# A change to a kernel

A Trainium2 kernel in Tile for eight cores. Each change is traced through the code before it is run; then its result is given, and at the end why.

## The inputs

From the reference program:

~~~python
kernel_name = 'mk_seq_postln_d2_jaxref_r4_0cb0ba'
~~~

The reference program's inputs, by name, type and shape, before any split over the cores:

~~~text
L0_attn_x: bfloat16 [8, 512, 256]
L0_attn_Wqkv: bfloat16 [256, 768]
L0_attn_bqkv: bfloat16 [768]
L0_attn_Wout: bfloat16 [256, 256]
L0_attn_bout: bfloat16 [256]
L0_ffn_base_W: bfloat16 [256, 256]
L0_ffn_base_b: bfloat16 [256]
L0_ffn_shared_A: bfloat16 [16, 256]
L0_ffn_shared_B: bfloat16 [256, 16]
L0_ffn_routed_A: bfloat16 [6, 16, 256]
L0_ffn_routed_B: bfloat16 [6, 256, 16]
L0_ffn_router_W: bfloat16 [6, 256]
L0_ffn_router_b: bfloat16 [6]
L1_attn_w_qkv: bfloat16 [256, 768]
L1_attn_w_proj: bfloat16 [256, 256]
L1_attn_b_proj: bfloat16 [256]
L1_ffn_router_w: bfloat16 [256, 8]
L1_ffn_router_b: bfloat16 [8]
L1_ffn_sw1: bfloat16 [256, 512]
L1_ffn_sb1: bfloat16 [512]
L1_ffn_sw2: bfloat16 [512, 256]
L1_ffn_sb2: bfloat16 [256]
L1_ffn_rw1: bfloat16 [8, 256, 512]
L1_ffn_rb1: bfloat16 [8, 512]
L1_ffn_rw2: bfloat16 [8, 512, 256]
L1_ffn_rb2: bfloat16 [8, 256]
~~~

## The kernel

This version passes the check below. Lines that stand in the diff are not repeated here, as marked.

~~~python
import contextlib
import numpy as np
import ml_dtypes
import concourse.bass as bass
from concourse import mybir
BF = mybir.dt.bfloat16
F32 = mybir.dt.float32
U32 = mybir.dt.uint32
ACT = mybir.ActivationFunctionType
ALU = mybir.AluOpType
AX = mybir.AxisListType
PSUM = bass.MemoryType.PSUM
bf16 = ml_dtypes.bfloat16
def input_shard_spec():
    return {"L0_attn_x": (("core_a", "core_b", "hbm"), None, None)}
def _split3(v):
    v = np.asarray(v, np.float64)
    a = v.astype(bf16).astype(np.float64)
    b = (v - a).astype(bf16).astype(np.float64)
    c = (v - a - b).astype(bf16).astype(np.float64)
    return a, b, c
def _consts():
    start = 2.0 ** (-(2.0 ** -1))
    slopes = np.asarray([start ** i for i in range(16)], np.float32).astype(np.float64)
    pos = np.arange(512)
    mv = np.stack([pos % 128, pos // 128 * 128, np.ones(512), np.ones(512)])
    st = np.zeros((4, 2, 4, 4, 32))
    for g in range(4):
        for h in range(4):
            a = _split3(4.0 * slopes[4 * g + h])
            for r in range(3):
                st[0, 0, g, h, 16 + r] = 1.0
                st[1, 0, g, h, 19 + r] = 1.0
                st[2, 0, g, h, 22 + r] = a[r]
                st[2, 0, g, h, 25 + r] = a[r]
                st[2, 1, g, h, 16 + r] = -a[r]
                st[2, 1, g, h, 19 + r] = -a[r]
                st[0, 1, g, h, 22 + r] = 1.0
                st[1, 1, g, h, 25 + r] = 1.0
    i = np.arange(128)
    ed = np.exp(-slopes[None, :, None] * np.abs(i[:, None, None] - i[None, None, :]))
# ... lines 42 to 51 stand in the diff
    return mv, st, ed, one, sgn
def kernel(tc, ins, outs):
    nc = tc.nc
    out = outs[0]
    V, S, G, T, D = nc.vector, nc.scalar, nc.gpsimd, nc.tensor, nc.sync
    mv_n, st_n, ed_n, one_n, sg_n = _consts()
    tmv = nc.inline_tensor(mv_n.astype(bf16), name="c_mv")
    tst = nc.inline_tensor(st_n.astype(bf16), name="c_st")
    ted = nc.inline_tensor(ed_n.astype(bf16), name="c_ed")
    ton = nc.inline_tensor(one_n.astype(bf16), name="c_on")
    misc = np.zeros((128, 16), np.float32)
    misc[:, 0:8] = np.arange(8)[None]
    misc[:, 8:9] = sg_n
# ... lines 65 to 71 stand in the diff
        ps = stk.enter_context(tc.tile_pool(name="ps", bufs=2, space=PSUM))
        xin = ins["L0_attn_x"].rearrange("b (t p) d -> p (b t) d", p=128)
        xs = cp.tile([128, 4, 256], BF, name="xs")
        D.dma_start(out=xs[:], in_=xin)
# ... lines 76 to 85 stand in the diff
        D.dma_start(out=cst[0:3, :, :, :, 0:16], in_=tst[0:3, :, :, :, 0:16])
        D.dma_start(out=cst[3:4, :, :, :, 0:16],
                    in_=ins["L0_attn_bqkv"][0:512].rearrange("(o a g h r) -> o a g h r", o=1, a=2, g=4, h=4))
        cmv = cp.tile([4, 512], BF, name="cmv")
        S.dma_start(out=cmv[:], in_=tmv[:, :])
        ms = cp.tile([128, 16], F32, name="ms")
        S.dma_start(out=ms[:], in_=tms[:, :])
        iota8, sgn, mhalf, epst = ms[:, 0:8], ms[:, 8:9], ms[:, 9:10], ms[:, 10:11]
        bv = cp.tile([128, 256], BF, name="bv")
        D.dma_start(out=bv[:], in_=ins["L0_attn_bqkv"][512:768].partition_broadcast(128))
# ... lines 96 to 107 stand in the diff
        G.memset(ra[:], 0.0)
        D.dma_start(out=ra[0:6, :], in_=ins["L0_ffn_router_W"][:, :])
        D.dma_start(out=ra[8:24, :], in_=ins["L0_ffn_shared_A"][:, :])
        D.dma_start(out=ra[24:120, :], in_=ins["L0_ffn_routed_A"].rearrange("e r d -> (e r) d"))
        rb = cp.tile([128, 2, 7, 16], BF, name="rb")
        D.dma_start(out=rb[:, :, 0, :], in_=ins["L0_ffn_shared_B"].rearrange("(k p) r -> p k r", p=128))
        for k in range(2):
            D.dma_start(out=rb[:, k, 1:7, :],
# ... lines 116 to 127 stand in the diff
        D.dma_start(out=wpj[:], in_=ins["L1_attn_w_proj"].rearrange("(k p) n -> p k n", p=128))
        bp = cp.tile([128, 256], BF, name="bp")
        D.dma_start(out=bp[:], in_=ins["L1_attn_b_proj"][:].partition_broadcast(128))
        rtw = cp.tile([128, 2, 8], BF, name="rtw")
        D.dma_start(out=rtw[:], in_=ins["L1_ffn_router_w"].rearrange("(k p) n -> p k n", p=128))
        r1 = cp.tile([36, 128], BF, name="r1")
        D.dma_start(out=r1[0:32, :], in_=ins["L1_ffn_rb1"].rearrange("e (h p) -> (e h) p", p=128))
        D.dma_start(out=r1[32:36, :], in_=ins["L1_ffn_sb1"].rearrange("(h p) -> h p", p=128))
        r2 = cp.tile([9, 256], BF, name="r2")
        D.dma_start(out=r2[0:8, :], in_=ins["L1_ffn_rb2"][:, :])
        D.dma_start(out=r2[8:9, :], in_=ins["L1_ffn_sb2"][None, :])
        ew1 = cp.tile([128, 9, 2, 512], BF, name="ew1")
        ew2 = cp.tile([128, 9, 4, 256], BF, name="ew2")
        for e in range(9):
            a = ins["L1_ffn_rw1"][e] if e < 8 else ins["L1_ffn_sw1"]
            b = ins["L1_ffn_rw2"][e] if e < 8 else ins["L1_ffn_sw2"]
            D.dma_start(out=ew1[:, e], in_=a.rearrange("(k p) n -> p k n", p=128))
            D.dma_start(out=ew2[:, e], in_=b.rearrange("(k p) n -> p k n", p=128))
        wqp = cp.tile([128, 2, 2, 4, 4, 32], BF, name="wqp")
        V.memset(wqp[:].rearrange("p a k g h r -> p (a k g h r)").bitcast(U32), 0)
# ... lines 148 to 154 stand in the diff
            t = mt(tag)[:].bitcast(BF)
            o = 0
            m = srcs[0].shape[1]
            for s_ in srcs:
                kk = s_.shape[0]
                T.transpose(t[0:m, o:o + kk], s_, ident[0:kk, 0:kk])
                o += kk
            i_ = t[0:m, 0:o]
            if len(dst.shape) == 3:
                i_ = i_.rearrange("p (a b) -> p a b", a=dst.shape[1])
            ecopy(eng, out=dst, in_=i_)
        xT = cp.tile([128, 2, 512], BF, name="xT")
        for k in range(2):
            tp(xT[:, k, :], [xs[:, t, 128 * k:128 * k + 128] for t in range(4)], (V, S)[k], ("o", "m")[k])
        for a in (1, 0):
            for k in range(2):
                ecopy((V, G)[a], out=wqp[:, a, k, :, :, 0:16],
                      in_=wqkv[:, k, 256 * a:256 * a + 256].rearrange("p (g h r) -> p g h r", g=4, h=4))
        qa = [cp.tile([128, 512], BF, name=f"qa{g}") for g in range(4)]
        km = [cp.tile([128, 512], BF, name=f"km{g}") for g in range(4)]
        kp = [cp.tile([128, 512], BF, name=f"kp{g}") for g in range(4)]
        def qkproj(g, first=False):
            for a, dst in ((1, km[g]), (0, qa[g])):
                p_ = mt("o" if first else "m")
                for k in range(2):
                    T.matmul(p_[:], lhsT=wqp[:, a, k, g].rearrange("p h r -> p (h r)"), rhs=xT[:, k, :],
                             start=(k == 0), stop=False)
                T.matmul(p_[:], lhsT=cst[:, a, g].rearrange("p h r -> p (h r)"), rhs=cmv[:], start=False, stop=True)
                ecopy(S if (first and a == 0) else V, out=dst[:], in_=p_[:])
                if a:
                    (V if first else G).tensor_scalar(out=kp[g][:], in0=dst[:], scalar1=sgn, scalar2=None, op0=ALU.mult)
        def vproj(J):
            p_ = mt("m")
            for k in range(2):
                T.matmul(p_[:, 0:256], lhsT=xT[:, k, 128 * J:128 * J + 128], rhs=wqkv[:, k, 512:768],
                         start=(k == 0), stop=(k == 1))
            V.tensor_tensor(out=vaug[:, J, :, 0:16], in0=p_[:, 0:256].rearrange("p (h r) -> p h r", r=16),
                            in1=bv[:].rearrange("p (h r) -> p h r", r=16), op=ALU.add)
        w0 = cp.tile([128, 2, 256], BF, name="w0")
        ra_t = cp.tile([128, 2, 120], BF, name="ra_t")
        rb_t = cp.tile([112, 256], BF, name="rb_t")
        b1t = cp.tile([128, 36], F32, name="b1t")
        def prep_late():
            for k in range(2):
                tp(w0[:, k, :], [bw[:, o, 128 * k:128 * k + 128] for o in range(2)], V)
# ... lines 200 to 207 stand in the diff
            s_ = ps.tile([128, 2, 4, 128], F32, tag="s", name="s", bufs=2)
# ... lines 209 to 265 stand in the diff
            ix = wp.tile([128, 8], U32, tag="ix", name="ix")
            xf = wp.tile([128, 2], F32, tag="xf", name="xf")
            mk = wp.tile([128, 8], F32, tag="mk", name="mk")
            e_ = wp.tile([128, 8], F32, tag="e_", name="e_")
            em = wp.tile([128, 8], F32, tag="em", name="em")
            s_ = wp.tile([128, 2], F32, tag="ssum", name="ssum")
            V.max(out=m8[:], in_=lg)
            V.tensor_scalar(out=nm[:], in0=m8[:, 0:1], scalar1=-1.0, scalar2=None, op0=ALU.mult)
            S.activation(out=e_[:], in_=lg, func=ACT.Exp, bias=nm[:], accum_out=s_[:, 0:1])
            V.max_index(out=ix[:], in_max=m8[:], in_values=lg)
            V.tensor_copy(out=xf[:], in_=ix[:, 0:2])
            V.tensor_scalar(out=mk[:], in0=iota8, scalar1=xf[:, 0:1], scalar2=None, op0=ALU.is_equal)
            V.scalar_tensor_tensor(out=mk[:], in0=iota8, scalar=xf[:, 1:2], in1=mk[:], op0=ALU.is_equal, op1=ALU.add)
# ... lines 279 to 306 stand in the diff
            G.memset(w7[:, 0:1], 1.0)
            V.scalar_tensor_tensor(out=rv[:], in0=s_[:, 0:1], scalar=1e-6, in1=s_[:, 1:2], op0=ALU.mult, op1=ALU.add)
            V.reciprocal(out=rv[:], in_=rv[:])
            V.tensor_scalar(out=w7[:, 1:7], in0=em[:, 0:6], scalar1=rv[:], scalar2=None, op0=ALU.mult)
# ... lines 311 to 393 stand in the diff
            G.tensor_copy(out=wtb[t][:, 0:8], in_=wts[t][:, 0:8])
# ... lines 395 to 413 stand in the diff
                y_ = mt("o")
                for i, t in enumerate(ts):
                    for b in range(4):
                        T.matmul(y_[:, 256 * i:256 * i + 256], lhsT=h_[:, b, 128 * i:128 * i + 128], rhs=ew2[:, e, b, :],
                                 start=(b == 0), stop=(b == 3 and e < 8))
                    if e == 8:
                        T.matmul(y_[:, 256 * i:256 * i + 256], lhsT=wT[t][:], rhs=r2[:], start=False, stop=True)
                for i, t in enumerate(ts):
                    yi = y_[:, 256 * i:256 * i + 256]
                    if e < 8:
                        V.scalar_tensor_tensor(out=acc[t][:], in0=yi, scalar=wts[t][:, e:e + 1],
                                               in1=(x3 if e == 0 else acc)[t][:], op0=ALU.mult, op1=ALU.add)
                    else:
                        V.tensor_tensor(out=acc[t][:], in0=yi, in1=acc[t][:], op=ALU.add)
            first(0)
            for e in range(9):
                if e < 8:
                    first(e + 1)
                if e == 0 and hook:
                    hook()
                second(e)
                if e == 4:
# ... lines 436 to 482 stand in the diff
~~~

## The check

Each version is built for the chip and then run in the instruction-level simulator with its race detector on. The run must end, and the outputs must be finite and agree with the reference within bounds. A version can fail by a data race, a semaphore race, a deadlock, NaN or inf, wrong values, a read of memory that it has not written, or a refusal by the build. The simulator fills memory that was never written with NaN and refuses most reads of bytes that still belong to an earlier tile. Tile gives a tile its slot at its first write; tiles of one tag take their slots in the order in which the code first writes them, while other ready work may be reordered; a deadlock over slots is found when the kernel is built.

## Change 1, to the kernel above

~~~diff
--- before.py
+++ after.py
@@ -42,10 +42,7 @@
     ident = np.eye(128)
     bd = np.kron(np.eye(8), np.ones((16, 16)))
     bdc = np.kron(np.eye(8), np.ones((16, 1)))
-    dsel = np.zeros((128, 4, 32))
-    for g in range(4):
-        dsel[:, g, g::4] = 1.0
-    one = np.concatenate([ident, bd, bdc, dsel.reshape(128, 128)], 1)
+    one = np.concatenate([ident, bd, bdc], 1)
     sgn = np.ones((128, 1))
     for h in range(4):
         sgn[32 * h + 16:32 * h + 32] = -1.0
@@ -65,7 +62,6 @@
     misc[:, 9] = -0.5
     misc[:, 10] = 1e-5
     tms = nc.inline_tensor(misc, name="c_ms")
-    padr = nc.inline_tensor(np.full((1, 2), -1e30).astype(bf16), name="c_pad")
     with contextlib.ExitStack() as stk:
         cp = stk.enter_context(tc.tile_pool(name="cp", bufs=1))
         wp = stk.enter_context(tc.tile_pool(name="wp", bufs=3))
@@ -76,10 +72,9 @@
         wqkv = cp.tile([128, 2, 768], BF, name="wqkv")
         wv_ = ins["L0_attn_Wqkv"].rearrange("(k p) n -> p k n", p=128)
         S.dma_start(out=wqkv[:, :, 0:512], in_=wv_[:, :, 0:512])
-        on = cp.tile([128, 392], BF, name="on")
+        on = cp.tile([128, 264], BF, name="on")
         D.dma_start(out=on[:], in_=ton[:, :])
         ident, bdm, bdc = on[:, 0:128], on[:, 128:256], on[:, 256:264]
-        dsel = on[:, 264:392].rearrange("p (g c) -> p g c", g=4)
         S.dma_start(out=wqkv[:, :, 512:768], in_=wv_[:, :, 512:768])
         cst = cp.tile([4, 2, 4, 4, 32], BF, name="cst")
         D.dma_start(out=cst[:, :, :, :, 16:32], in_=tst[:, :, :, :, 16:32])
@@ -96,12 +91,10 @@
         ed = cp.tile([128, 16, 128], BF, name="ed")
         for g in range(4):
             D.dma_start(out=ed[:, 4 * g:4 * g + 4, :], in_=ted[:, 4 * g:4 * g + 4, :])
-        wo = cp.tile([128, 4, 256], BF, name="wo")
-        G.memset(wo[:], 0.0)
-        wov = ins["L0_attn_Wout"].rearrange("(g h r) d -> h r g d", g=4, h=4)
-        for h in range(4):
-            D.dma_start(out=wo[32 * h:32 * h + 16, :, :], in_=wov[h])
-        D.dma_start(out=wo[16:17, 0, :], in_=ins["L0_attn_bout"][None, :])
+        wo = cp.tile([128, 2, 256], BF, name="wo")
+        D.dma_start(out=wo[:], in_=ins["L0_attn_Wout"].rearrange("(k p) n -> p k n", p=128))
+        bo = cp.tile([128, 256], BF, name="bo")
+        D.dma_start(out=bo[:], in_=ins["L0_attn_bout"][:].partition_broadcast(128))
         bw = cp.tile([128, 2, 256], BF, name="bw")
         D.dma_start(out=bw[:], in_=ins["L0_ffn_base_W"].rearrange("(k p) n -> p k n", p=128))
         ra = cp.tile([128, 256], BF, name="ra")
@@ -116,12 +109,10 @@
                         in_=ins["L0_ffn_routed_B"][:, 128 * k:128 * k + 128, :].rearrange("e p r -> p e r"))
         bb = cp.tile([128, 256], BF, name="bb")
         D.dma_start(out=bb[:], in_=ins["L0_ffn_base_b"][:].partition_broadcast(128))
-        rbi = cp.tile([1, 16], BF, name="rbi")
-        D.dma_start(out=rbi[:, 0:6], in_=ins["L0_ffn_router_b"][None, :])
-        D.dma_start(out=rbi[:, 6:8], in_=padr[:, :])
-        D.dma_start(out=rbi[:, 8:16], in_=ins["L1_ffn_router_b"][None, :])
-        onr = cp.tile([1, 128], BF, name="onr")
-        G.memset(onr[:], 1.0)
+        rbi = cp.tile([128, 16], BF, name="rbi")
+        G.memset(rbi[:], -1e30)
+        D.dma_start(out=rbi[:, 0:6], in_=ins["L0_ffn_router_b"][:].partition_broadcast(128))
+        D.dma_start(out=rbi[:, 8:16], in_=ins["L1_ffn_router_b"][:].partition_broadcast(128))
         w1 = cp.tile([128, 2, 768], BF, name="w1")
         D.dma_start(out=w1[:], in_=ins["L1_attn_w_qkv"].rearrange("(k p) n -> p k n", p=128))
         wpj = cp.tile([128, 2, 256], BF, name="wpj")
@@ -148,7 +139,7 @@
         vaug = cp.tile([128, 4, 16, 32], BF, name="vaug")
         G.memset(vaug[:], 1.0)
         def mt(tag="m"):
-            return ps.tile([128, 512], F32, tag=tag, name="mt_" + tag, bufs={"m": 1, "o": 2, "d": 1}.get(tag, 2))
+            return ps.tile([128, 512], F32, tag=tag, name="mt_" + tag, bufs=2)
         def ecopy(eng, **kw):
             (eng.copy if eng is S else eng.tensor_copy)(**kw)
         def tp(dst, srcs, eng, tag="m"):
@@ -200,8 +191,9 @@
                 tp(ra_t[:, k, :], [ra[0:120, 128 * k:128 * k + 128]], V)
             tp(rb_t[:], [rb[:, k].rearrange("p e r -> p (e r)") for k in range(2)], V)
             tp(b1t[:], [r1[0:36, :]], V)
-        att = cp.tile([128, 4, 512], BF, name="att")
-        units = [(qq, g, pp) for qq in range(4) for g in range(4) for pp in range(2)]
+        attok = [cp.tile([128, 16, 16], BF, name=f"attok{t}") for t in range(4)]
+        dens = cp.tile([128, 4, 16], F32, name="dens")
+        units = [(qq, g, pp) for q0 in (0, 2) for g in range(4) for qq in (q0, q0 + 1) for pp in range(2)]
         ptiles, otiles = {}, {}
         def emit_s(u):
             qq, g, pp = u
@@ -209,57 +201,56 @@
             qs = slice(128 * qq, 128 * qq + 128)
             for J in range(4):
                 ks = slice(128 * J, 128 * J + 128)
+                n = 16 if J == qq else 32
+                kk = km if J <= qq else kp
                 for hh in range(2):
                     r = 32 * (2 * pp + hh)
-                    n = 16 if J == qq else 32
-                    kk = km if J <= qq else kp
                     T.matmul(s_[:, hh, J, :], lhsT=kk[g][r:r + n, ks], rhs=qa[g][r:r + n, qs], start=True, stop=True)
-            p_ = wp.tile([128, 2, 4, 128], BF, tag="p", name="p", bufs=4)
+            p_ = wp.tile([128, 2, 4, 128], BF, tag="p", name="p", bufs=6)
             S.activation(out=p_[:], in_=s_[:], func=ACT.Exp, scale=0.25)
             h0 = 4 * g + 2 * pp
-            eng = G if u != units[-1] else V
+            eng = G if u not in units[-3:] else V
             eng.tensor_tensor(out=p_[:, :, qq, :], in0=p_[:, :, qq, :], in1=ed[:, h0:h0 + 2, :], op=ALU.mult)
             ptiles[u] = p_
-        def emit_pv(u):
-            qq, g, pp = u
+        def emit_pv(qq, g):
             if qq not in otiles:
-                otiles[qq] = (mt("o"), mt("d"))
-            o_, d_ = otiles[qq]
-            p_ = ptiles.pop(u)
+                otiles[qq] = mt("o")
+            o_ = otiles[qq]
+            pp_ = [ptiles.pop((qq, g, pp)) for pp in range(2)]
             Js = [J for J in range(4) if J != qq] + [qq]
             for n, J in enumerate(Js):
-                for hh in range(2):
-                    h = 2 * pp + hh
+                for h in range(4):
                     T.matmul(o_[32 * h:32 * h + 32, 128 * g:128 * g + 128], lhsT=vaug[:, J, 4 * g + h, :],
-                             rhs=p_[:, hh, J, :], start=(n == 0), stop=(n == 3), tile_position=(0, 32 * h))
-            for n, J in enumerate(Js):
-                for hh in range(2):
-                    h = 2 * pp + hh
-                    T.matmul(d_[32 * h:32 * h + 32, 0:128], lhsT=dsel[:, g, :],
-                             rhs=p_[:, hh, J, :], start=(g == 0 and n == 0), stop=(g == 3 and n == 3),
-                             tile_position=(0, 32 * h))
-        def norm(qq):
-            o_, d_ = otiles.pop(qq)
-            rc = wp.tile([128, 128], F32, tag="rc", name="rc")
-            rbc = wp.tile([128, 4, 128], F32, tag="rbc", name="rbc")
-            V.reciprocal(out=rc[:], in_=d_[:, 0:128])
-            for g in range(4):
-                V.stream_shuffle(out=rbc[:, g, :], in_=rc[:], mask=[g] * 32)
-            V.tensor_tensor(out=att[:, :, 128 * qq:128 * qq + 128], in0=o_[:].rearrange("p (g q) -> p g q", g=4),
-                            in1=rbc[:], op=ALU.mult)
-        def layernorm(r_, dst, fast):
+                             rhs=pp_[h // 2][:, h % 2, J, :], start=(n == 0), stop=(n == 3), tile_position=(0, 32 * h))
+        def norm(qq, gp, fast):
+            o_ = otiles[qq]
+            oe = wp.tile([128, 256], BF, tag="oe", name="oe")
+            ecopy(S if fast else V, out=oe[:], in_=o_[:, 256 * gp:256 * gp + 256])
+            t_ = mt("m")[:].bitcast(BF)
+            for i in range(2):
+                T.transpose(t_[:, 128 * i:128 * i + 128], oe[:, 128 * i:128 * i + 128], ident)
+            tv = t_[:, 0:256].rearrange("p (h c) -> p h c", c=32)
+            rc = wp.tile([128, 8], F32, tag="rcn", name="rcn")
+            V.reciprocal(out=rc[:], in_=tv[:, :, 16])
+            V.tensor_tensor(out=attok[qq][:, 8 * gp:8 * gp + 8, :], in0=tv[:, :, 0:16],
+                            in1=rc[:].unsqueeze(2).broadcast_to([128, 8, 16]), op=ALU.mult)
+            V.tensor_copy(out=dens[:, qq, 8 * gp:8 * gp + 8], in_=tv[:, :, 16])
+        def stats(r_, shift=None):
             bs = wp.tile([128, 6], F32, tag="bs", name="bs")
             mv = wp.tile([128, 2], F32, tag="mv", name="mv")
-            rs = wp.tile([128, 1], F32, tag="rs", name="rs")
+            rs = wp.tile([128, 1], F32, tag="rs", name="rs", bufs=5)
             V.bn_stats(out=bs[:], in_=r_)
             V.bn_aggr(out=mv[:], in_=bs[:])
-            if fast:
-                S.activation(out=rs[:], in_=mv[:, 1:2], func=ACT.Ln, bias=epst)
-                S.activation(out=rs[:], in_=rs[:], func=ACT.Exp, scale=-0.5)
-            else:
-                G.tensor_tensor(out=rs[:], in0=mv[:, 1:2], in1=epst, op=ALU.add)
-                G.tensor_tensor(out=rs[:], in0=rs[:], in1=mhalf, op=ALU.pow)
+            V.tensor_scalar(out=rs[:], in0=mv[:, 1:2], scalar1=1e-5, scalar2=None, op0=ALU.add)
+            G.tensor_tensor(out=rs[:], in0=rs[:], in1=mhalf, op=ALU.pow)
+            return mv, rs
+        def layernorm(r_, dst):
+            mv, rs = stats(r_)
             V.tensor_scalar(out=dst, in0=r_, scalar1=mv[:, 0:1], scalar2=rs[:], op0=ALU.subtract, op1=ALU.mult)
+        def center(r_, dst):
+            mv, rs = stats(r_)
+            V.tensor_scalar(out=dst, in0=r_, scalar1=mv[:, 0:1], scalar2=None, op0=ALU.subtract)
+            return rs
         def top2(lg):
             m8 = wp.tile([128, 8], F32, tag="m8", name="m8")
             nm = wp.tile([128, 1], F32, tag="nm", name="nm")
@@ -279,28 +270,34 @@
             V.scalar_tensor_tensor(out=em[:], in0=e_[:], scalar=1.0, in1=mk[:], op0=ALU.mult, op1=ALU.mult,
                                    accum_out=s_[:, 1:2])
             return em, s_
-        def bigs(name):
-            return [cp.tile([128, 256], BF, name=f"{name}_{t}") for t in range(4)], \
-                   [cp.tile([128, 2, 128], BF, name=f"{name}T_{t}") for t in range(4)]
-        x1, x1T = bigs("x1")
-        x2, x2T = bigs("x2")
+        x2 = [cp.tile([128, 256], BF, name=f"x2_{t}") for t in range(4)]
         x3 = [cp.tile([128, 256], BF, name=f"x3_{t}") for t in range(4)]
         x3T = [cp.tile([128, 2, 256], BF, name=f"x3T_{h}") for h in range(2)]
+        xsb = cp.tile([128, 4, 256], F32, name="xsb")
+        x2b = [cp.tile([128, 256], F32, name=f"x2b_{t}") for t in range(4)]
+        kq = [cp.tile([128, 512], BF, name=f"kq{t}") for t in range(4)]
+        qT = [cp.tile([128, 2, 128], BF, name=f"qT{t}") for t in range(4)]
+        va = [cp.tile([128, 2, 129], BF, name=f"va{t}") for t in range(4)]
         def l0_tail(t, fast):
-            ts = slice(128 * t, 128 * t + 128)
-            tags = ["o", "s2", "m", "o"] if fast else ["m"] * 4
+            ev = S if fast else V
+            aT = wp.tile([128, 2, 128], BF, tag="aT", name="aT")
+            tp(aT[:], [attok[t][:, 8 * k:8 * k + 8, :].rearrange("p h c -> p (h c)") for k in range(2)], ev, "m")
             p_ = mt("m")
-            for g in range(4):
-                T.matmul(p_[:, 0:256], lhsT=att[:, g, ts], rhs=wo[:, g, :], start=(g == 0), stop=(g == 3))
+            for k in range(2):
+                T.matmul(p_[:, 0:256], lhsT=aT[:, k, :], rhs=wo[:, k, :], start=(k == 0), stop=(k == 1))
             rr = wp.tile([128, 256], F32, tag="rr", name="rr")
-            V.tensor_tensor(out=rr[:], in0=p_[:, 0:256], in1=xs[:, t, :], op=ALU.add)
-            layernorm(rr[:], x1[t][:], fast)
-            tp(x1T[t][:], [x1[t][:, 128 * k:128 * k + 128] for k in range(2)], V, "o" if fast else "m")
-            pr = mt("m")
-            for k in range(2):
-                T.matmul(pr[:, 0:120], lhsT=x1T[t][:, k, :], rhs=ra_t[:, k, :], start=(k == 0), stop=False)
-            T.matmul(pr[:, 0:8], lhsT=onr[:], rhs=rbi[:, 0:8], start=False, stop=True)
-            em, s_ = top2(pr[:, 0:8])
+            V.tensor_tensor(out=rr[:], in0=p_[:, 0:256], in1=xsb[:, t, :], op=ALU.add)
+            xc = wp.tile([128, 256], BF, tag="xc", name="xc")
+            rs = center(rr[:], xc[:])
+            xcT = wp.tile([128, 2, 128], BF, tag="xcT", name="xcT")
+            tp(xcT[:], [xc[:, 128 * k:128 * k + 128] for k in range(2)], ev, "m")
+            pr = mt("o" if fast else "m")
+            for k in range(2):
+                T.matmul(pr[:, 0:120], lhsT=xcT[:, k, :], rhs=ra_t[:, k, :], start=(k == 0), stop=(k == 1))
+            p2 = mt("m")
+            lg = wp.tile([128, 8], F32, tag="lg", name="lg")
+            V.scalar_tensor_tensor(out=lg[:], in0=pr[:, 0:8], scalar=rs[:], in1=rbi[:, 0:8], op0=ALU.mult, op1=ALU.add)
+            em, s_ = top2(lg[:])
             hs = wp.tile([128, 112], BF, tag="hs", name="hs")
             rv = wp.tile([128, 1], F32, tag="rv", name="rv")
             w7 = wp.tile([128, 7], F32, tag="w7", name="w7")
@@ -311,83 +308,97 @@
             V.tensor_tensor(out=hs[:].rearrange("p (e r) -> p e r", r=16),
                             in0=pr[:, 8:120].rearrange("p (e r) -> p e r", r=16),
                             in1=w7[:].unsqueeze(2).broadcast_to([128, 7, 16]), op=ALU.mult)
+            hT = wp.tile([112, 128], BF, tag="hT", name="hT")
+            tp(hT[:], [hs[:]], ev, "o" if fast else "m")
+            for k in range(2):
+                T.matmul(p2[:, 0:256], lhsT=xcT[:, k, :], rhs=w0[:, k, :], start=(k == 0), stop=False)
+            for k in range(2):
+                T.matmul(p2[:, 128 * k:128 * k + 128], lhsT=xcT[:, k, :], rhs=ident, start=False, stop=False)
+            T.matmul(p2[:, 0:256], lhsT=hT[:], rhs=rb_t[:], start=False, stop=True)
             r2_ = wp.tile([128, 256], F32, tag="rr", name="rr2")
-            G.tensor_tensor(out=r2_[:], in0=x1[t][:], in1=bb[:], op=ALU.add)
-            hT = wp.tile([112, 128], BF, tag="hT", name="hT")
-            tp(hT[:], [hs[:]], V, "o" if fast else "m")
-            p2 = mt("m")
-            for k in range(2):
-                T.matmul(p2[:, 0:256], lhsT=x1T[t][:, k, :], rhs=w0[:, k, :], start=(k == 0), stop=False)
-            T.matmul(p2[:, 0:256], lhsT=hT[:], rhs=rb_t[:], start=False, stop=True)
-            V.tensor_tensor(out=r2_[:], in0=p2[:, 0:256], in1=r2_[:], op=ALU.add)
-            layernorm(r2_[:], x2[t][:], fast)
-            tp(x2T[t][:], [x2[t][:, 128 * k:128 * k + 128] for k in range(2)], V, "o" if fast else "m")
-        kq = [cp.tile([128, 512], BF, name=f"kq{t}") for t in range(4)]
-        va = [cp.tile([128, 2, 129], BF, name=f"va{t}") for t in range(4)]
+            V.scalar_tensor_tensor(out=r2_[:], in0=p2[:, 0:256], scalar=rs[:], in1=bb[:], op0=ALU.mult, op1=ALU.add)
+            yc = wp.tile([128, 256], BF, tag="xc", name="yc")
+            rs2 = center(r2_[:], yc[:])
+            ycT = wp.tile([128, 2, 128], BF, tag="xcT", name="ycT")
+            tp(ycT[:], [yc[:, 128 * k:128 * k + 128] for k in range(2)], ev, "m")
+            pk = mt("m")
+            for k in range(2):
+                T.matmul(pk[:, 256:512], lhsT=ycT[:, k, :], rhs=w1[:, k, 256:512], start=(k == 0), stop=(k == 1))
+            pv = mt("o" if fast else "m")
+            for k in range(2):
+                T.matmul(pv[:, 0:256], lhsT=ycT[:, k, :], rhs=w1[:, k, 512:768], start=(k == 0), stop=(k == 1))
+            for k in range(2):
+                T.matmul(pk[:, 0:256], lhsT=ycT[:, k, :], rhs=w1[:, k, 0:256], start=(k == 0), stop=(k == 1))
+            a_ = wp.tile([128, 512], F32, tag="ea", name="ea")
+            b_ = wp.tile([128, 512], F32, tag="eb", name="eb")
+            for c in ((slice(256, 512), slice(0, 256)) if fast else (slice(0, 512),)):
+                V.tensor_scalar(out=a_[:, c], in0=pk[:, c], scalar1=rs2[:], scalar2=0.0, op0=ALU.mult, op1=ALU.min)
+                S.activation(out=b_[:, c], in_=a_[:, c], func=ACT.Exp)
+                if fast:
+                    S.activation(out=a_[:, c], in_=pk[:, c], func=ACT.Relu, scale=rs2[:])
+                else:
+                    V.tensor_scalar(out=a_[:, c], in0=pk[:, c], scalar1=rs2[:], scalar2=0.0, op0=ALU.mult, op1=ALU.max)
+                V.tensor_tensor(out=kq[t][:, c], in0=a_[:, c], in1=b_[:, c], op=ALU.add)
+                if c.start:
+                    V.tensor_scalar(out=va[t][:, :, 0:128], in0=pv[:, 0:256].rearrange("p (f c) -> p f c", f=2),
+                                    scalar1=rs2[:], scalar2=None, op0=ALU.mult)
+            if not fast:
+                V.tensor_scalar(out=va[t][:, :, 0:128], in0=pv[:, 0:256].rearrange("p (f c) -> p f c", f=2),
+                                scalar1=rs2[:], scalar2=None, op0=ALU.mult)
+            tp(qT[t][:], [kq[t][:, 128 * k:128 * k + 128] for k in range(2)], ev, "m")
+            G.tensor_scalar(out=x2b[t][:], in0=yc[:], scalar1=rs2[:], scalar2=None, op0=ALU.mult)
+            G.tensor_tensor(out=x2b[t][:], in0=x2b[t][:], in1=bp[:], op=ALU.add)
         for t in range(4):
             G.memset(va[t][:], 1.0)
-        def l1_kvq(t, fast):
-            p_ = mt("m")
-            for k in range(2):
-                T.matmul(p_[:, 0:256], lhsT=x2T[t][:, k, :], rhs=w1[:, k, 256:512], start=(k == 0), stop=(k == 1))
+        kvm = cp.tile([128, 2, 136], BF, name="kvm")
+        kvp = {}
+        def l1_kv(ts_, first, last):
+            if first:
+                kvp[0] = ps.tile([128, 2, 512], F32, tag="s", name="kvp", bufs=2)
+            p_ = kvp[0]
             for f in range(2):
-                for k in range(2):
-                    T.matmul(p_[:, 256 + 128 * f:384 + 128 * f], lhsT=w1[:, k, 128 * f:128 * f + 128],
-                             rhs=x2T[t][:, k, :], start=(k == 0), stop=(k == 1))
-            a_ = wp.tile([128, 512], F32, tag="ea", name="ea")
-            b_ = wp.tile([128, 512], F32, tag="eb", name="eb")
-            S.activation(out=a_[:], in_=p_[:], func=ACT.Relu, scale=-1.0)
-            S.activation(out=b_[:], in_=a_[:], func=ACT.Exp, scale=-1.0)
-            V.scalar_tensor_tensor(out=kq[t][:], in0=p_[:], scalar=0.0, in1=b_[:], op0=ALU.max, op1=ALU.add)
-            pv = mt("o" if fast else "m")
-            for k in range(2):
-                T.matmul(pv[:, 0:256], lhsT=x2T[t][:, k, :], rhs=w1[:, k, 512:768], start=(k == 0), stop=(k == 1))
-            V.tensor_copy(out=va[t][:, :, 0:128], in_=pv[:, 0:256].rearrange("p (f c) -> p f c", f=2))
-        kvm = cp.tile([128, 2, 136], BF, name="kvm")
-        def l1_kv():
-            for f in range(2):
-                p_ = mt(("o", "m")[f])
-                for t in range(4):
-                    T.matmul(p_[:, 0:129], lhsT=kq[t][:, 128 * f:128 * f + 128], rhs=va[t][:, f, :],
-                             start=(t == 0), stop=(t == 3))
-                V.tensor_scalar(out=kvm[:, f, 128:136], in0=bdc, scalar1=p_[:, 128:129], scalar2=None, op0=ALU.mult)
-                V.tensor_tensor(out=kvm[:, f, 0:128], in0=p_[:, 0:128], in1=bdm, op=ALU.mult)
+                for t in ts_:
+                    T.matmul(p_[:, f, 0:129], lhsT=kq[t][:, 256 + 128 * f:384 + 128 * f], rhs=va[t][:, f, :],
+                             start=(first and t == ts_[0]), stop=(last and t == ts_[-1]))
+            if last:
+                for f in range(2):
+                    V.tensor_scalar(out=kvm[:, f, 128:136], in0=bdc, scalar1=p_[:, f, 128:129], scalar2=None,
+                                    op0=ALU.mult)
+                    V.tensor_tensor(out=kvm[:, f, 0:128], in0=p_[:, f, 0:128], in1=bdm, op=ALU.mult)
         wts = [cp.tile([128, 9], F32, name=f"wts{t}") for t in range(4)]
         wtb = [cp.tile([128, 9], BF, name=f"wtb{t}") for t in range(4)]
         wT = [cp.tile([9, 128], BF, name=f"wT{t}") for t in range(4)]
         for t in range(4):
             G.memset(wtb[t][:], 1.0)
-        def l1_tail(t, fast=True):
-            yp = ps.tile([128, 2, 4, 128], F32, tag="s", name="yp", bufs=2)
+        def l1_tail(t):
+            yp = mt("o")
             for f in range(2):
-                T.matmul(yp[:, 0].rearrange("p a b -> p (a b)")[:, 136 * f:136 * f + 136], lhsT=kq[t][:, 256 + 128 * f:384 + 128 * f],
-                         rhs=kvm[:, f, :], start=True, stop=True)
-            ypv = yp[:, 0].rearrange("p a b -> p (a b)")[:, 0:272].rearrange("p (f c) -> p f c", f=2)
+                T.matmul(yp[:, 136 * f:136 * f + 136], lhsT=qT[t][:, f, :], rhs=kvm[:, f, :], start=True, stop=True)
+            ypv = yp[:, 0:272].rearrange("p (f c) -> p f c", f=2)
             rc = wp.tile([128, 2, 8], F32, tag="rcy", name="rcy")
             V.reciprocal(out=rc[:], in_=ypv[:, :, 128:136])
             y_ = wp.tile([128, 256], BF, tag="y_", name="y_")
-            for f in range(2):
-                V.tensor_tensor(out=y_[:, 128 * f:128 * f + 128].rearrange("p (h e) -> p h e", e=16),
-                                in0=ypv[:, f, 0:128].rearrange("p (h e) -> p h e", e=16),
-                                in1=rc[:, f].unsqueeze(2).broadcast_to([128, 8, 16]), op=ALU.mult)
+            V.tensor_tensor(out=y_[:].rearrange("p (f h e) -> p f h e", f=2, e=16),
+                            in0=ypv[:, :, 0:128].rearrange("p f (h e) -> p f h e", e=16),
+                            in1=rc[:].unsqueeze(3).broadcast_to([128, 2, 8, 16]), op=ALU.mult)
             yT = wp.tile([128, 2, 128], BF, tag="yT", name="yT")
-            tp(yT[:], [y_[:, 128 * k:128 * k + 128] for k in range(2)], S, "o")
+            tp(yT[:], [y_[:, 128 * k:128 * k + 128] for k in range(2)], S, "m")
+            p_ = mt("o")
+            for k in range(2):
+                T.matmul(p_[:, 0:256], lhsT=yT[:, k, :], rhs=wpj[:, k, :], start=(k == 0), stop=(k == 1))
             rr = wp.tile([128, 256], F32, tag="rr", name="rr3")
-            G.tensor_tensor(out=rr[:], in0=x2[t][:], in1=bp[:], op=ALU.add)
-            p_ = mt("o")
-            for k in range(2):
-                T.matmul(p_[:, 0:256], lhsT=yT[:, k, :], rhs=wpj[:, k, :], start=(k == 0), stop=(k == 1))
-            V.tensor_tensor(out=rr[:], in0=p_[:, 0:256], in1=rr[:], op=ALU.add)
-            layernorm(rr[:], x3[t][:], fast)
+            V.tensor_tensor(out=rr[:], in0=p_[:, 0:256], in1=x2b[t][:], op=ALU.add)
+            layernorm(rr[:], x3[t][:])
             tp(x3T[t // 2][:, :, 128 * (t % 2):128 * (t % 2) + 128],
                [x3[t][:, 128 * k:128 * k + 128] for k in range(2)], S, "m")
         def router1(t):
             xt = x3T[t // 2][:, :, 128 * (t % 2):128 * (t % 2) + 128]
-            pr = mt("d")
-            for k in range(2):
-                T.matmul(pr[:, 0:8], lhsT=xt[:, k, :], rhs=rtw[:, k, :], start=(k == 0), stop=False)
-            T.matmul(pr[:, 0:8], lhsT=onr[:], rhs=rbi[:, 8:16], start=False, stop=True)
-            em, s_ = top2(pr[:, 0:8])
+            pr = mt("o")
+            for k in range(2):
+                T.matmul(pr[:, 0:8], lhsT=xt[:, k, :], rhs=rtw[:, k, :], start=(k == 0), stop=(k == 1))
+            lg = wp.tile([128, 8], F32, tag="lg", name="lg1")
+            V.tensor_tensor(out=lg[:], in0=pr[:, 0:8], in1=rbi[:, 8:16], op=ALU.add)
+            em, s_ = top2(lg[:])
             rv = wp.tile([128, 1], F32, tag="rv", name="rv1")
             V.reciprocal(out=rv[:], in_=s_[:, 0:1])
             V.tensor_scalar(out=wts[t][:, 0:8], in0=em[:], scalar1=rv[:], scalar2=None, op0=ALU.mult)
@@ -395,19 +406,20 @@
         acc = [cp.tile([128, 256], F32, name=f"acc{t}") for t in range(4)]
         every = [cp.tile([128, 8, 256], BF, name=f"every{t}") for t in range(4)]
         fin = [cp.tile([128, 256], BF, name=f"fin{t}") for t in range(4)]
-        def moe(qh, hook=None):
-            ts = (2 * qh, 2 * qh + 1)
+        def moe(ts, hook=None):
+            nt = len(ts)
+            N = 128 * nt
+            xq = x3T[ts[0] // 2][:, :, 128 * (ts[0] % 2):128 * (ts[0] % 2) + N]
             hb = {}
             def first(e):
-                s_ = ps.tile([128, 2, 4, 128], F32, tag="s", name="sh", bufs=2)
-                s4 = s_[:].rearrange("p a b c -> p (a b c)").rearrange("p (b n) -> p b n", b=4)
-                h_ = wp.tile([128, 4, 256], BF, tag="h", name="h")
+                s_ = ps.tile([128, 4, N], F32, tag="s", name="sh", bufs=2)
+                h_ = wp.tile([128, 4, N], BF, tag="h", name="h")
                 for b in range(4):
                     for k in range(2):
-                        T.matmul(s4[:, b, :], lhsT=ew1[:, e, k, 128 * b:128 * b + 128],
-                                 rhs=x3T[qh][:, k, :], start=(k == 0), stop=(k == 1))
+                        T.matmul(s_[:, b, :], lhsT=ew1[:, e, k, 128 * b:128 * b + 128],
+                                 rhs=xq[:, k, :], start=(k == 0), stop=(k == 1))
                 for b in range(4):
-                    S.activation(out=h_[:, b, :], in_=s4[:, b, :], func=ACT.Gelu, bias=b1t[:, 4 * e + b:4 * e + b + 1])
+                    S.activation(out=h_[:, b, :], in_=s_[:, b, :], func=ACT.Gelu, bias=b1t[:, 4 * e + b:4 * e + b + 1])
                 hb[e] = h_
             def second(e):
                 h_ = hb.pop(e)
@@ -436,47 +448,46 @@
                     for t in ts:
                         tp(wT[t][:], [wtb[t][:]], V, "m")
             for t in ts:
-                layernorm(acc[t][:], fin[t][:], False)
+                layernorm(acc[t][:], fin[t][:])
         qkproj(0, True)
+        G.tensor_tensor(out=xsb[:], in0=xs[:], in1=bo[:].unsqueeze(1).broadcast_to([128, 4, 256]), op=ALU.add)
         pend = []
+        def pv_next():
+            qq, g = pend.pop(0)
+            emit_pv(qq, g)
+            if g % 2 == 1:
+                norm(qq, g // 2, qq == 3 and g == 3)
         for n, u in enumerate(units):
             emit_s(u)
-            if n < 4:
-                vproj(n)
-            if n in (0, 2, 4):
-                qkproj(n // 2 + 1)
-            pend.append(u)
-            if len(pend) > 1 and n >= 4:
-                while len(pend) > 1:
-                    v = pend.pop(0)
-                    emit_pv(v)
-                    if v[1] == 3 and v[2] == 1:
-                        norm(v[0])
-            if n == 8:
+            if n < 2:
+                vproj(2 * n)
+                vproj(2 * n + 1)
+            if n in (1, 5, 9):
+                qkproj(n // 4 + 1)
+            if n % 2 == 0 and n >= 4:
+                pv_next()
+            if n % 2 == 1:
+                pend.append(u[:2])
+            if n == 11:
                 prep_late()
-            if n in (11, 19, 27):
-                l0_tail(n // 8 - 1, False)
-                l1_kvq(n // 8 - 1, False)
-        emit_pv(pend.pop(0))
-        norm(3)
+            if n in (18, 23, 30):
+                l0_tail({18: 0, 23: 1, 30: 2}[n], False)
+        while pend:
+            pv_next()
+        l1_kv((0, 1, 2), True, False)
         l0_tail(3, True)
-        l1_kvq(3, True)
-        l1_kv()
-        l1_tail(0)
-        l1_tail(1)
-        router1(0)
-        router1(1)
-        l1_tail(2)
-        l1_tail(3)
-        router1(2)
-        router1(3)
+        l1_kv((3,), False, True)
+        for t in range(4):
+            l1_tail(t)
+        for t in range(4):
+            router1(t)
         ov = out.rearrange("r (t p) d -> p r t d", p=128)
         with tc.collective(replica_groups=[list(range(8))], shared_outs=[e[:] for e in every], sems=4) as cc:
-            for qh in range(2):
-                moe(qh)
-                for t in (2 * qh, 2 * qh + 1):
+            for ts in ((0, 1), (2,), (3,)):
+                moe(ts)
+                for t in ts:
                     cc.remote_dma_broadcast_einops(every[t][:], fin[t][:], remote_sem=cc.sems[t],
                                                    repeat="R p d -> S p R d")
-                for t in (2 * qh, 2 * qh + 1):
+                for t in ts:
                     cc.wait_inc(cc.sems[t], 16, acquire=[every[t][:]])
                     (D if t % 2 else S).dma_start(out=ov[:, :, t, :], in_=every[t][:])
~~~

### Trace

1. The hunks in order.
- `dsel` leaves `one`, which narrows from 392 to 264 columns. `padr` goes, and `on` becomes [128, 264].
- `wo` becomes [128, 2, 256] from one DMA. `bo` is a new broadcast tile.
- `rbi` becomes [128, 16], a memset and two broadcast DMAs. `onr` goes.
- `mt` gives every tag two buffers. Tag "d" goes.
- `att` becomes four `attok` tiles, and `dens` is new. `units` is reordered so that qq pairs interleave, and tag "p" gets 6 buffers.
- `emit_pv` takes (qq, g). `norm` takes a half gp and transposes. `stats` and `center` are new.
- `l0_tail` absorbs the K/Q/V projection. `x1`, `x1T`, `x2T` go; `xsb`, `x2b`, `qT` arrive.
- `l1_kv` is split over two calls on one "s" tile. `l1_tail` and `router1` move to "o" and "m".
- `moe` takes a token-tile tuple. The main loop gets a new pacing of `pv_next` and `l0_tail`.

2. Constants. `ident`, `bdm`, `bdc` take columns 0:128, 128:256, 256:264, and 128+128+8 = 264. No printed use of `dsel`, `onr` or `padr` remains after the diff. This matches.

3. `rbi`. Do columns 6:8 hold something? `G.memset(rbi[:], -1e30)` fills all 16, then DMAs write 0:6 and 8:16. Tile orders the overlapping writes, so padding stays at -1e30 and `lg` is defined in all eight columns. `ra` rows 6:8 are zeroed by its memset, so `pr[:, 6:8]` is finite.

4. PSUM space. "s" is [128, 2, 4, 128] F32, 4096 bytes or 2 banks, times 2 buffers gives 4 banks. "m" and "o" take 2 each. The total is 8 of 8 banks. `kvp` is also 4096 bytes; the `moe` tile with N=128 is 2048 bytes. Everything fits.

5. Accumulation in the "o" tile. For fixed g, the J loop interleaves four h groups in one bank. Each writes partitions 32h to 32h+31, a separate quadrant, and the Trainium skill's PSUM page states that `first_mm` clears bits for the bank times the quadrants written, so no group clears another's. The next g starts in the same quadrants only after the earlier groups have stopped; its clearing touches bits, not data, so earlier columns survive until `norm` copies them.

6. `l1_kv`. f=0 and f=1 occupy separate banks of `kvp` ([128, 2, 512] F32). The start flag is set for t=0 in each bank; the second call has `first` False and stops at t=3. No "s" tile is first written between the calls, since `l0_tail(3, True)` uses only "m" and "o". The partial sums survive.

7. `p2` in `l0_tail`. `p2 = mt("m")` precedes the tile of `tp(hT[:], ...)`, but its first matmul comes after it, so slots go to hT's tile first. In the slow form `pr` holds one "m" slot until `hs` is made and hT's transpose takes the other; both are released before `ycT`. There is no cycle. One start at k=0 over columns 0:256 opens the bank, and the identity products and `rb_t` add to it. The algebra is rs*(xc W0 + xc + h B) + bb, consistent.

8. `pk`: columns 256:512 finish, then 0:256 starts in the same bank. The second start clears bits only, and nothing accumulates into 256:512 afterwards. Good.

9. Tag "p". At n=4, units 0 to 4 are live, five tiles, when `pv_next` consumes two. At n=6, units 2 to 6 are five again. Six buffers suffice.

10. Pacing: is each `attok[t]` complete when `l0_tail(t)` reads it? `units` runs q0, g, qq, pp, so the pairs appended to `pend` are, by index: 0 (0,0), 1 (1,0), 2 (0,1), 3 (1,1), 4 (0,2), 5 (1,2), 6 (0,3), 7 (1,3), 8 (2,0), 9 (3,0), 10 (2,1), 11 (3,1), 12 (2,2), 13 (3,2), 14 (2,3), 15 (3,3). Index k is appended at n = 2k+1. `if n % 2 == 0 and n >= 4: pv_next()` pops index k at n = 2k+4.

11. First trip: `l0_tail(0, False)` at n=18. Index 6, (0,3), is popped at n=16, and there `g % 2 == 1` runs `norm(0, 1, ...)`. Heads 0 to 7 came with index 2 at n=8. `attok[0]` is complete.

12. Middle trip: `l0_tail(1, False)` at n=23. Index 7, (1,3), is popped at n=18. Complete.

13. Last trip in the loop: `l0_tail(2, False)` at n=30. The pop at n=30 is index 13, (3,2), whose g is even, so no `norm` runs. `pend` still holds (2,3), appended at n=29. Its pop would fall at n=32, outside the 32 units, so it happens only in `while pend: pv_next()` after the loop. Heads 0 to 7 of tile 2 were written by `norm(2, 0, ...)` at index 10, n=24; heads 8 to 15 have no writer yet.

14. Does another line fill those bytes? `attok` is allocated in `cp` with one buffer. The hunk shows no memset of it, and its only writer is `V.tensor_tensor(out=attok[qq][:, 8 * gp:8 * gp + 8, :], ...)`. In `l0_tail(2)`, `tp(aT[:], [attok[t][:, 8 * k:8 * k + 8, :] ...])` with k=1 reads heads 8 to 15. Tile derives dependencies from the order of tracing, so the later `norm(2, 1, False)` is ordered after this read, as a write-after-read, rather than before it. Reordering cannot repair that.

15. Consequence. The transpose takes 128 columns that nothing has written; the simulator holds NaN there. It would pass into `aT[:, 1]`, then `rr`, the statistics and `l1_kv`. The faulty access itself is the read of unwritten SBUF.

16. Remaining places. `l0_tail(3, True)` follows the drained `pend`, so `attok[3]` is complete. The `moe` slice for ts (3,) takes columns 128:256 of `x3T[1]`, and `ts` with one entry uses `y_[:, 0:256]`. Semaphores stay one per t with 16 per wait.

17. Weighing. One fault was found and it is certain on every schedule: half of `attok[2]` is read one pair too early. The expected failure is a read of never-written memory at the first transpose of `l0_tail(2, False)`; the alternative label is the NaN it would spread.

Verdict before the run: it reads memory that it has not written, or goes out of bounds (chance of passing: 4 in 100).

### Result

The version produced NaN or inf.

~~~text
concourse.bass_interp.WorkerFailure: Worker process crashed during simulation: 1 (exit code 1), 2 (exit code 1), 3 (exit code 1), 4 (exit code 1), 5 (exit code 1), 6 (exit code 1), 7 (exit code 1), 8 (exit code 1)
Worker 1 raised bass_rust.NonfiniteError: mt_m_1219 has 16384 nan elements, 50%
(The other workers' errors are in this exception's `raised`, and on stderr.)
~~~

## Trying a fix

Steps 13 to 15 found this. The 16384 NaN elements, 50%, fit the k=1 half (128 by 128) of the 256-column transpose in mt_m_1219. The repair must place norm(2, 1, False) before l0_tail(2, False); one pop after the unit loop supplies it.

~~~diff
--- before.py
+++ after.py
@@ -471,6 +471,8 @@
             if n == 11:
                 prep_late()
-            if n in (18, 23, 30):
-                l0_tail({18: 0, 23: 1, 30: 2}[n], False)
+            if n in (18, 23):
+                l0_tail({18: 0, 23: 1}[n], False)
+        pv_next()
+        l0_tail(2, False)
         while pend:
             pv_next()
~~~

After unit 31, pend holds (2,3) and (3,3). The added pop writes heads 8 to 15 of attok[2] before its tail reads them, and the drain then finishes tile 3. At most five "p" tiles are live against six buffers, and the slow tail takes only "m" slots while otiles[3] keeps its "o" slot. The remaining risk is a numerical or slot fault that the NaN hid in the large rewrite. Chance of passing: 86 in 100.

The patched version passed the check.

The run confirms that the third tail, placed after the pop of (2,3), reads no NaN; the patched version was not run on a chip. The patch cures the fault. It gives up one part of the change: the third tail no longer stands among the unit trips. Another place would be the pop's guard: with `n >= 2`, index k is popped at n = 2k+2, so (2,3) comes at n=30, before that trip's tail. This was not run.

## Why change 1 failed

Tile takes dependencies from the order in which the code writes the accesses, so a read traced before its writer gets whatever the memory held. Before the change `units` had qq outermost: unit 23, the last of tile 2, was popped at n=24, and `norm(2)` ran there, before `l0_tail(2, False)` at n=27.

On a chip the harm is real (not run): heads 8 to 15 of tile 2 would be leftover SBUF bytes, giving wrong outputs without an error.

The trace in hindsight. Steps 10, 13 and 14 decided it, and they hold on a recount: 2·13+4 = 30, and index 10 is popped at n=24. Step 17 and the verdict chose the wrong label: the run reported NaN, which step 17 gave as the alternative. The cause that step 17 names, the unwritten read, stands; the message shows it through the NaN in PSUM rather than as a refused read. The patched version bears this out: the pops keep their place after unit 31, and only the third tail moves, to between the last two of them. No deciding step rested on left-out lines.

To carry over. When a change reorders a software-pipelined unit list whose consumers stand at fixed trip numbers, kept or new, compute for each consumer the trip that pops its last producer, including whether that pop falls only in the drain after the loop, and check that the pop is written before the consumer.
